# A change to a kernel

A Trainium2 kernel in Tile. Each change is traced through the code before it is run; then its result is given, and at the end why.

## The inputs

From the reference program:

~~~python
kernel_name = 'mk_gnn_preln_d2_gnn_r8_868b84'
~~~

The reference program's inputs, by name, type and shape:

~~~text
x: float32 [10000, 64]
src: int32 [160000]
dst: int32 [160000]
edge_attr_64: float32 [160000, 64]
L0_gnn_encW: float32 [64, 64]
L0_gnn_encb: float32 [64]
L0_gnn_eencW: float32 [64, 64]
L0_gnn_eencb: float32 [64]
L0_gnn_convW1: float32 [4, 64, 128]
L0_gnn_convb1: float32 [4, 128]
L0_gnn_convLnG: float32 [4, 128]
L0_gnn_convLnB: float32 [4, 128]
L0_gnn_convW2: float32 [4, 128, 64]
L0_gnn_convb2: float32 [4, 64]
L0_gnn_t: float32 [4]
L0_gnn_normG: float32 [4, 64]
L0_gnn_normB: float32 [4, 64]
L0_gnn_linW: float32 [64, 64]
L0_gnn_linb: float32 [64]
L1_gnn_WQ: float32 [64, 64]
L1_gnn_bQ: float32 [64]
L1_gnn_WK: float32 [64, 64]
L1_gnn_bK: float32 [64]
L1_gnn_WE: float32 [64, 64]
L1_gnn_bE: float32 [64]
L1_gnn_WV: float32 [64, 64]
L1_gnn_bV: float32 [64]
~~~

## The kernel

This version passes the check below. Parts that the changes do not touch are left out, as marked.

~~~python
from contextlib import ExitStack
import concourse.bass as bass
import concourse.tile as tile
from concourse import mybir
from concourse.bass import ds
from concourse.masks import make_identity, make_upper_triangular
from concourse._compat import with_exitstack
F32 = mybir.dt.float32
BF = mybir.dt.bfloat16
I32 = mybir.dt.int32
AF = mybir.ActivationFunctionType
OP = mybir.AluOpType
AX = mybir.AxisListType
P = 128
NEG = -1.0e30
G = 128
CG = 4
CE = CG * G
@with_exitstack
def kernel_body(ctx: ExitStack, tc: tile.TileContext, a, out):
    nc = tc.nc
    N, D = a["x"].shape
    NE = a["src"].shape[0]
    L = a["L0_gnn_t"].shape[0]
    D2 = 2 * D
    H = 8
    NT = (N + P - 1) // P
    NT2 = NT + NT % 2
    NP = NT * P
# ... lines 30 to 48 stand in the diff
    dram = ctx.enter_context(tc.tile_pool(name="dram", bufs=1, space=bass.MemoryType.DRAM))
    def ps(name, shape, bufs=1):
        return psum.tile(shape, F32, name=name, bufs=bufs)
    def ps_a(shape):
        return ps("z", shape, 3)
    src_s = dram.tile([NE], I32, name="src_s")
    dst_s = dram.tile([NE], I32, name="dst_s")
    ea_s = dram.tile([NE, D], F32, name="ea_s")
    order = dram.tile([NE, 4], I32, name="order")
# ... lines 58 to 64 stand in the diff
    keeps_d = dram.tile([2, HALF], BF, name="keeps_d")
    nc.scalar.preload_act_table_set("natural_log_exp_and_others")
    ident = const.tile([P, P], F32, name="ident")
    make_identity(nc, ident)
    identb = const.tile([P, P], BF, name="identb")
# ... lines 70 to 72 left out
    ones = const.tile([P, P], F32, name="ones")
    nc.vector.memset(ones, 1.0)
    upper = const.tile([P, P], F32, name="upper")
    make_upper_triangular(nc, upper, val=1.0, diag=True)
    iota_row = const.tile([P, P], F32, name="iota_row")
    nc.gpsimd.iota(iota_row, pattern=[[1, P]], base=0, channel_multiplier=0,
                   allow_small_or_imprecise_dtypes=True)
    iota_b = const.tile([P, P], BF, name="iota_b")
# ... lines 81 to 86 stand in the diff
    zero1 = const.tile([P, 1], F32, name="zero1")
    nc.vector.memset(zero1, 0.0)
    neg1 = const.tile([P, 1], F32, name="neg1")
    nc.vector.memset(neg1, NEG)
    empty = const.tile([1, D2 + D], F32, name="empty")
    for h in range(2):
        nc.vector.memset(empty[:, h * D:h * D + 32], 1.0)
        nc.vector.memset(empty[:, h * D + 32:(h + 1) * D], -EPS)
    nc.vector.memset(empty[:, D2:], 0.0)
    nc.sync.dma_start(st0[2 * HALF:2 * HALF + 1, :], empty[:, 0:D2])
    nc.sync.dma_start(st1[2 * HALF:2 * HALF + 1, :], empty[:, D2:])
    def load(name, shape, ap):
        t = const.tile(shape, F32, name=name)
        nc.sync.dma_start(t, ap)
        return t
# ... lines 102 to 107 left out
    XT = nodes.tile([P, NT2 * D], F32, name="XT")
    XIT = nodes.tile([P, NT2 * D], F32, name="XIT")
    XR = XIT.rearrange("p (i d) -> p i d", d=D)
# ... lines 111 to 113 left out
            nc.sync.dma_start(t[s * D:(s + 1) * D, :], v[:, None])
        return t
    def spread_row(name, v):
        return load(name, [P, v.shape[0]], v[None, :].to_broadcast([P, v.shape[0]]))
    encW = twice("encW", a["L0_gnn_encW"])
# ... lines 119 to 158 stand in the diff
        nc.vector.memset(over_half[s * D:(s + 1) * D, s * D:(s + 1) * D], 1.0 / D)
    tcol = load("tcol", [P, L], a["L0_gnn_t"][None, :].to_broadcast([P, L]))
    teps = const.tile([P, L], F32, name="teps")
    nc.vector.tensor_scalar_mul(teps, tcol, EPS)
    linW = twice("linW", a["L0_gnn_linW"])
# ... lines 164 to 166 left out
    DQ = D2 + D
    WKVQ = const.tile([P, 2, DQ], F32, name="WKVQ")
    nc.vector.memset(WKVQ, 0.0)
    bKVQ = const.tile([P, DQ], F32, name="bKVQ")
    for n, to in (("K", slice(0, D2, 2)), ("V", slice(1, D2, 2)), ("Q", slice(D2, DQ))):
        w = twice("W" + n, a["L1_gnn_W" + n])
        for s in range(2):
            nc.vector.tensor_copy(WKVQ[s * D:(s + 1) * D, s, to], w[s * D:(s + 1) * D, s * D:(s + 1) * D])
        nc.vector.tensor_copy(bKVQ[:, to], spread_row("b" + n, a["L1_gnn_b" + n]))
    heads = const.tile([P, P], F32, name="heads")
    nc.vector.tensor_reduce(
        heads[:, 0:P // H], ident.rearrange("p (h d) -> p h d", d=H), AX.X, OP.add)
    nc.vector.tensor_scalar_mul(heads[:, 0:P // H], heads[:, 0:P // H], INV_SQRT_D)
    head_sum = const.tile([P, P], F32, name="head_sum")
    nc.vector.tensor_copy(head_sum.rearrange("p (h d) -> p h d", d=H),
                          heads[:, 0:P // H, None].to_broadcast([P, P // H, H]))
    idxA = const.tile([P, R, KT], I32, name="idxA")
    idxB = const.tile([P, R, KT], I32, name="idxB")
# ... lines 185 to 189 left out
    begins = const.tile([P, NT], I32, name="begins")
    second = const.tile([P, 1], I32, name="second")
    amid = const.tile([P, NT], F32, name="amid")
# ... lines 193 to 197 left out
    def rows(v):
        return v.rearrange("(r w) -> r w", w=W)
    edge = None
# ... lines 201 to 221 left out
    def prepare(src, dst, falls=None):
        with tc.tile_pool(name="marks", bufs=1) as pool:
            prepare_marks(pool, dst, falls)
        with tc.tile_pool(name="cols", bufs=1) as pool:
            prepare_indices(pool, src, dst)
    def prepare_marks(pool, dst, falls):
        near = {}
        for name, sh in (("cur", 0), ("before", -1), ("after", 1)):
# ... lines 230 to 242 left out
            last = MX - 1 if sh > 0 else MX
# ... lines 244 to 278 left out
            pf = ps("dec", [1, 2])
# ... lines 280 to 339 left out
    def place_nodes(pool, cnt, tag):
# ... lines 341 to 350 left out
        before = pool.tile([P, NT], F32, name="nbefore")
        nc.vector.tensor_sub(before, upto, cnt)
        return upto, before
    def rows_of_nodes(pool, ph):
        def t(name):
            return pool.tile([P, NT], F32, name="rn_" + name, bufs=1)
        V = nc.vector
        cnt = t("cnt")
        V.tensor_copy(cnt, ph)
        upto, before = place_nodes(pool, cnt, "ept")
        some = t("some")
        V.tensor_scalar(some, cnt, 0.0, None, op0=OP.is_gt)
        ra, rb, inb = t("ra"), t("rb"), t("inb")
        V.tensor_scalar(inb, before, float(HALF), None, op0=OP.is_ge)
        V.tensor_scalar(ra, upto, float(HALF), 2.0, op0=OP.min, op1=OP.mult)
        V.tensor_scalar_add(ra, ra, -2.0)
        V.tensor_scalar(rb, before, -2.0, float(2 * NE - 1), op0=OP.mult, op1=OP.add)
        V.tensor_sub(rb, rb, ra)
        V.tensor_mul(rb, rb, inb)
        V.tensor_add(ra, ra, rb)
        V.tensor_scalar_add(ra, ra, float(-2 * HALF))
        V.tensor_mul(ra, ra, some)
        V.tensor_scalar_add(ends, ra, float(2 * HALF))
        ba, bb, spare = t("ba"), t("bb"), t("spare")
# ... lines 375 to 381 stand in the diff
        sec = t("sec")
        V.tensor_scalar(sec, bb, sp1, None, op0=OP.subtract)
        V.tensor_mul(sec, sec, amid)
        sec1 = pool.tile([P, 1], F32, name="rn_sec1")
        V.tensor_reduce(sec1, sec, AX.X, OP.add)
        V.tensor_add(second, sec1, sp1)
# ... lines 388 to 429 stand in the diff
        to_table(table, t[:, :n, :], i0, n)
# ... lines 431 to 451 stand in the diff
        unsorted = nc.values_load(flag[0:1, 0:1])
    def sort_edges():
        with tc.tile_pool(name="sort", bufs=1) as sp:
            lower = sp.tile([P, P], F32, name="lower")
            nc.vector.tensor_sub(lower, ones, upper)
            ph = ps("hist", [P, NT])
            for j in range(0, R * KT, 5):
                add_counts(*count(sp, ph, j, j + 5))
            cnt = sp.tile([P, NT], F32, name="cnt")
            nc.vector.tensor_copy(cnt, ph)
            _, free = place_nodes(sp, cnt, "ept")
            eid = sp.tile([P, KT], I32, name="eid")
            nc.gpsimd.iota(eid, pattern=[[P, KT]], base=0, channel_multiplier=1)
            with tc.For_i(0, R, 1) as r:
# ... lines 466 to 468 left out
                with nc.allow_non_contiguous_dma(reason="edges that come in no order"):
                    nc.sync.dma_start(s_c, a["src"][ds(r * W, W)].rearrange("(k p) -> p k", p=P))
                    nc.sync.dma_start(d_c, a["dst"][ds(r * W, W)].rearrange("(k p) -> p k", p=P))
# ... lines 472 to 475 left out
                nc.vector.tensor_scalar_add(eid, eid, float(W))
# ... lines 477 to 479 left out
                for k in range(KT):
# ... lines 481 to 490 left out
                    at = sp.tile([P, 2], F32, name="at", bufs=3)
                    nc.vector.scalar_tensor_tensor(scr, pt[:, 1, :], d_f[:, k:k + 1], lower,
                                                   op0=OP.is_equal, op1=OP.mult, accum_out=at[:, 0:1])
                    pg = ps("lg", [P, NT])
# ... lines 495 to 500 left out
                    ph = ps("dec", [P, NT])
                    nc.tensor.matmul(ph, ol, oh, start=True, stop=True)
                    nc.vector.tensor_add(free, free, ph)
                    nc.gpsimd.indirect_dma_start(
                        out=order, out_offset=bass.IndirectOffsetOnAxis(ap=pos[:, 0:1], axis=0),
                        in_=pay[:, k, :], in_offset=None)
            o_r = sp.tile([R, W, 4], I32, name="o_r")
            nc.sync.dma_start(o_r, order.rearrange("(r w) c -> r w c", w=W))
            for c, to in ((0, dst_s), (1, src_s)):
                o_c = sp.tile([R, W], I32, name="o_c", bufs=2)
                nc.vector.tensor_copy(o_c, o_r[:, :, c])
                nc.sync.dma_start(rows(to), o_c)
            with tc.For_i(0, R, 1) as r:
                pid = sp.tile([P, KT], I32, name="pid", bufs=2)
                with nc.allow_non_contiguous_dma(reason="edges that come in no order"):
                    nc.sync.dma_start(
                        pid, order[ds(r * W, W), 2:3].rearrange("(k p) c -> p (k c)", p=P))
                er = sp.tile([P, KT, D], F32, name="er", bufs=2)
                for k in range(KT):
                    nc.gpsimd.indirect_dma_start(
                        out=er[:, k, :], out_offset=None, in_=a["edge_attr_64"],
                        in_offset=bass.IndirectOffsetOnAxis(ap=pid[:, k:k + 1], axis=0))
                nc.sync.dma_start(ea_s[ds(r * W, W), :].rearrange("(k p) d -> p k d", p=P), er)
    zeros = const.tile([P, 512], F32, name="zeros")
    nc.vector.memset(zeros, 0.0)
    def gather(t, table, idx):
# ... lines 527 to 534 stand in the diff
        ea = edge.tile([P, CE], F32, name="ea", bufs=3)
        nc.sync.dma_start(ea[:, :n * G], eaT[:, cols])
        return ea
    def load_rows(k, ea_rows):
        g0, n, cols = span(k)
        er = edge.tile([P, 2, CG, D], F32, name="er", bufs=3)
        e1 = NE - g0 * G
        nc.sync.dma_start(er[:, 0, :n, :],
                          ea_rows[g0 * G:(g0 + n) * G, :].rearrange("(g p) d -> p g d", p=G))
        nc.sync.dma_start(er[:, 1, :n, :],
                          ea_rows[e1 - n * G:e1, :].rearrange("(g p) d -> p g d", p=G))
        return er
    def turn_rows(k, er):
        g0, n, cols = span(k)
        pt = ps("ept", [P, CE])
        for g in range(n):
            nc.tensor.matmul(pt[:D, g * G:(g + 1) * G], er[:, 0, g, :], ident, start=True, stop=True)
            nc.tensor.matmul(pt[D:, g * G:(g + 1) * G], er[:, 1, n - 1 - g, :], anti,
                             start=True, stop=True)
        ea = edge.tile([P, CE], F32, name="ea", bufs=3)
        nc.scalar.activation(ea[:, :n * G], pt[:, :n * G], AF.Copy)
        nc.sync.dma_start(eaT[:, cols], ea[:, :n * G])
        return ea
    class InOrder:
        def __init__(self):
            self.block, self.last = nc.cur_bb.bb, {}
            self.seen = len(self.block.instructions)
        def __call__(self):
            for ins in self.block.instructions[self.seen:]:
                before = self.last.get(ins.engine)
                if before is not None:
                    tc.add_manual_dep(
                        ins, before.name,
                        mybir.DependencyInfo(mybir.DependencyClass.NoSync, mybir.DependencyReason.DATA),
                        reason="order")
                self.last[ins.engine] = ins
            self.seen = len(self.block.instructions)
    def load_marks(k, rows):
        g0, n, cols = span(k)
# ... lines 574 to 577 left out
    V, S = nc.vector, nc.scalar
    def softmax_layer(l, ea_rows=None):
        prev = {}
        ph = ps("hist", [P, NT]) if ea_rows is not None else None
        per = 9
        if ph is not None:
            numbers = ps("oe", [P, P])
            V.tensor_copy(numbers, iota_row)
        def fetch(k):
            return load_marks(k, ends_d), load_ea(k) if ea_rows is None else load_rows(k, ea_rows)
        def front(k, marks, ea):
            g0, n, cols = span(k)
            m = n * G
            xg = edge.tile([P, CG, 2, D], F32, name="xg", bufs=7)
# ... lines 592 to 599 left out
            lg = ps("lg", [P, CE])
            S.activation(lg[:, :m], z[:, :m], AF.Relu)
            S.activation(lg[:, :m], lg[:, :m], AF.Identity, bias=teps[:, l:l + 1],
                         scale=tcol[:, l:l + 1])
            u = edge.tile([P, CE + 1], F32, name="u")
            last = prev.get("u", neg1)
# ... lines 606 to 609 left out
            up = edge.tile([P, CE], F32, name="up")
# ... lines 611 to 615 left out
        def decay(k, up):
            g0, n, cols = span(k)
            m = n * G
            dec = ps("dec", [P, CE])
# ... lines 620 to 626 left out
        def back(k, z, u, dec, e):
            g0, n, cols = span(k)
            m = n * G
            me = edge.tile([P, CE], F32, name="me", bufs=1)
            V.scalar_tensor_tensor(me[:, :m], z[:, :m], 0.0, e[:, :m], op0=OP.max, op1=OP.mult)
            se = edge.tile([P, CE], F32, name="se")
            V.tensor_tensor_scan(se[:, :m], dec[:, :m], e[:, :m], prev.get("e", zero1),
                                 op0=OP.mult, op1=OP.add)
            sm = edge.tile([P, CE], F32, name="sm")
            V.tensor_tensor_scan(sm[:, :m], dec[:, :m], me[:, :m], prev.get("m", zero1),
                                 op0=OP.mult, op1=OP.add)
            prev["e"], prev["m"] = se[:, m - 1:m], sm[:, m - 1:m]
            if k == NC - 1:
                fin = edge.tile([P, 3], F32, name="fin", bufs=1)
                V.tensor_copy(fin[:, 0:1], u[:, m:m + 1])
                V.tensor_copy(fin[:, 1:2], se[:, m - 1:m])
                V.tensor_copy(fin[:, 2:3], sm[:, m - 1:m])
                pb = ps("oe", [D, 3])
                nc.tensor.matmul(pb, ident[:, D:], fin, start=True, stop=True)
                far = edge.tile([D, 3], F32, name="far", bufs=1)
                V.tensor_copy(far, pb)
                top = edge.tile([D, 4], F32, name="top", bufs=1)
                V.tensor_add(top[:, 0:1], far[:, 0:1], bothneg[:D, :])
                V.tensor_max(top[:, 1:2], top[:, 0:1], fin[:D, 0:1])
                V.tensor_sub(top[:, 2:3], fin[:D, 0:1], top[:, 1:2])
                V.tensor_sub(top[:, 3:4], top[:, 0:1], top[:, 1:2])
                S.activation(top[:, 2:4], top[:, 2:4], AF.Exp)
                for i, t in ((1, se), (2, sm)):
# ... lines 655 to 661 stand in the diff
                "(b e s) (h x) -> s h e b x", e=32, s=2, h=2)
            for q in range(4):
                nc.sync.dma_start(rows_out[q // 2, q % 2],
                                  so[q * 32:(q + 1) * 32, :m // 32].rearrange("p b i c -> p b (i c)"))
        order = InOrder()
        got = [fetch(k) for k in range(2)]
        ea = got[0][1] if ea_rows is None else turn_rows(0, got[0][1])
        held, counts = None, []
        for k in range(NC):
            if k + 2 < NC:
                got.append(fetch(k + 2))
            z, u, up, e = front(k, got[k][0], ea)
            if k + 1 < NC:
                ea = got[k + 1][1] if ea_rows is None else turn_rows(k + 1, got[k + 1][1])
            for c in counts:
                add_counts(*c)
            if counts and counts[-1][-1] == R * KT:
                rows_of_nodes(edge, ph)
            if held is not None:
                back(k - 1, *held)
            held = z, u, decay(k, up), e
# ... lines 683 to 816 stand in the diff
        step = P * 512
        for f in range(0, 2 * HALF * D, step):
            w = min(step, 2 * HALF * D - f) // P
            nc.sync.dma_start(flat[f:f + w * P].rearrange("(p w) -> p w", p=P), zeros[:, :w])
    def attention_layer():
        prev = {}
        def fetch(k):
            g0, n, cols = span(k)
            q = edge.tile([P, CG, 2, D], F32, name="q", tag="er", bufs=3)
            nc.sync.dma_start(
                q[:, :n], qs[2 * g0 * G:2 * (g0 + n) * G, :].rearrange("(g p s) d -> p g s d", p=G, s=2))
            return load_marks(k, keeps_d), q, load_ea(k)
        def ahead(k, keep, q, ea):
            g0, n, cols = span(k)
            m = n * G
            pq = ps("oe", [P, CE])
            for g in range(n):
                nc.tensor.matmul(pq[:, g * G:(g + 1) * G], q[:, g, :, :].rearrange("p s d -> p (s d)"),
                                 ident, start=True, stop=True)
            pe = ps("hist", [P, CE])
            nc.tensor.matmul(pe[:, :m], WE, ea[:, :m], start=True, stop=True)
            qh = edge.tile([P, CE], F32, name="qh", tag="u")
            V.tensor_tensor_scan(qh[:, :m], keep[:, :m], pq[:, :m], prev.get("q", zero1),
                                 op0=OP.mult, op1=OP.add)
            prev["q"] = qh[:, m - 1:m]
            eq = edge.tile([P, CE], F32, name="eq", tag="sm")
            V.scalar_tensor_tensor(eq[:, :m], pe[:, :m], bE, qh[:, :m], op0=OP.add, op1=OP.mult)
            return eq
        def fetch_kv(k):
            g0, n, cols = span(k)
            kvs = []
            for g in range(n):
                if g % 2 == 0:
                    kvs.append(edge.tile([P, 2, 2, D2], F32, name="kv", tag="xg", bufs=7))
# ... lines 851 to 853 left out
        def scores(k, kvs, eq):
            g0, n, cols = span(k)
            m = n * G
            pk = ps_a([P, CE])
            pv = ps_a([P, CE])
            for pt, d0 in ((pk, 0), (pv, 1)):
                for g in range(n):
                    nc.tensor.matmul(pt[:, g * G:(g + 1) * G],
# ... lines 862 to 864 left out
            psc = ps("dec", [P, CE])
            nc.tensor.matmul(psc[:, :m], head_sum, eq[:, :m], start=True, stop=True)
            return pv, psc
        def weights(k, psc):
            m = span(k)[1] * G
            sc = edge.tile([P, CE], F32, name="sc", tag="e")
            V.tensor_scalar(sc[:, :m], psc[:, :m], -5.0, 5.0, op0=OP.max, op1=OP.min)
            S.activation(sc[:, :m], sc[:, :m], AF.Exp)
            return sc
        def back(k, keep, pv, sc):
            g0, n, cols = span(k)
            m = n * G
            wv = ps("lg", [P, CE])
            V.tensor_mul(wv[:, :m], pv[:, :m], sc[:, :m])
            s = edge.tile([P, CE], F32, name="s1", tag="se")
            V.tensor_tensor_scan(s[:, :m], keep[:, :m], wv[:, :m], prev.get("s", zero1),
                                 op0=OP.mult, op1=OP.add)
            prev["s"] = s[:, m - 1:m]
            if k == NC - 1:
                fin = edge.tile([P, 1], F32, name="fin", bufs=1)
                V.tensor_copy(fin, s[:, m - 1:m])
                pb = ps("oe", [D, 1])
# ... lines 887 to 893 stand in the diff
            for q in range(4):
                nc.sync.dma_start(rows_out[q // 2, q % 2], so[q * 32:(q + 1) * 32, :m // 32])
        order = InOrder()
        got = [fetch(k) for k in range(2)]
        made = ahead(0, *got[0])
        held = None
        for k in range(NC):
            kvs = fetch_kv(k)
            if k + 2 < NC:
                got.append(fetch(k + 2))
            pv, psc = scores(k, kvs, made)
            if held is not None:
                back(k - 1, *held)
            held = got[k][0], pv, weights(k, psc)
            if k + 1 < NC:
# ... lines 909 to 914 stand in the diff
        sort_edges()
        prepare(src_s, dst_s)
        with tc.tile_pool(name="edge", bufs=2) as edge:
            softmax_layer(0, ea_s)
    with cmp.Else():
        with tc.tile_pool(name="edge", bufs=2) as edge:
            softmax_layer(0, a["edge_attr_64"])
    edge = ctx.enter_context(tc.tile_pool(name="edge", bufs=2))
    node_layer(0)
    clear_queries()
# ... lines 925 to 935 stand in the diff
        V.tensor_add(g[:, :n, :], g[:, :n, :], XR[:, i0:i0 + n, :])
        full = min(n, NT - 1 - i0)
        if full:
            nc.sync.dma_start(
                out[i0 * P:(i0 + full) * P, :].rearrange("(i p) d -> p i d", p=P), g[:, :full, :])
        if full < n:
            nc.sync.dma_start(out[(NT - 1) * P:, :], g[:LAST, n - 1, :])
# ... lines 943 to 964 left out
~~~

## The check

Each version is built for the chip and then run in the instruction-level simulator with its race detector on. The run must end, and the outputs must be finite and agree with the reference within bounds. A version can fail by a data race, a semaphore race, a deadlock, NaN or inf, wrong values, a read of memory that it has not written, or a refusal by the build. The simulator fills memory that was never written with NaN and refuses most reads of bytes that still belong to an earlier tile. Tile gives a tile its slot at its first write; tiles of one tag take their slots in the order in which the code first writes them, while other ready work may be reordered; a deadlock over slots is found when the kernel is built.

## Change 1, to the kernel above

~~~diff
--- before.py
+++ after.py
@@ -30,19 +30,23 @@
     LAST = N - (NT - 1) * P
     HALF = NE // 2
     NG = HALF // G
-    NC = (NG + CG - 1) // CG
+    chunks = [(g, CG) for g in range(0, NG - 5, CG)] + [(NG - 5, 2), (NG - 3, 2), (NG - 1, 1)]
+    NC = len(chunks)
     W = 1280
     R = NE // W
     KT = W // P
     MW = 4 * CE
     MR = HALF // MW
     MX = HALF - MR * MW
-    assert 2 * NG * G == NE and R * W == NE and R <= P and NT <= P and MR < 64 and 0 < MX < MW
+    assert NG % CG == 1 and 2 * NG * G == NE and R * W == NE and R <= P and NT <= P and MR < 64 and 0 < MX < MW
     EPS = 1e-7
     LN_EPS = 1e-5
     INV_SQRT_D = float(1.0 / (D // H) ** 0.5)
     GRP = 8
     groups = [(i, min(GRP, NT - i)) for i in range(0, NT, GRP)]
+    sizes = [GRP] * ((NT - 15) // GRP) + [6, 4, 2, 3]
+    tapered = [(sum(sizes[:i]), n) for i, n in enumerate(sizes)]
+    assert sum(sizes) == NT
     const = ctx.enter_context(tc.tile_pool(name="const", bufs=1))
     nodes = ctx.enter_context(tc.tile_pool(name="nodes", bufs=1))
     psum = ctx.enter_context(tc.tile_pool(name="psum", bufs=1, space=bass.MemoryType.PSUM))
@@ -58,7 +62,7 @@
     eaT = dram.tile([P, HALF], F32, name="eaT")
     tables = [dram.tile([NP, D], F32, name=f"table{i}") for i in range(L)]
     kv_table = dram.tile([NP, D2], F32, name="kv_table")
-    qs = dram.tile([2 * HALF + P, D], F32, name="qs")
+    qs = dram.tile([2 * HALF + NP + P, D], F32, name="qs")
     st0 = dram.tile([2 * HALF + 1, D2], F32, name="st0")
     st1 = dram.tile([2 * HALF + 1, D], F32, name="st1")
     ends_d = dram.tile([2, HALF], BF, name="ends_d")
@@ -81,6 +85,9 @@
     nc.vector.tensor_copy(iota_b, iota_row)
     pid_f = const.tile([P, 1], F32, name="pid_f")
     nc.gpsimd.iota(pid_f, pattern=[[0, 1]], base=0, channel_multiplier=1,
+                   allow_small_or_imprecise_dtypes=True)
+    spare_row = const.tile([P, NT], F32, name="spare_row")
+    nc.gpsimd.iota(spare_row, pattern=[[P, NT]], base=2 * HALF, channel_multiplier=1,
                    allow_small_or_imprecise_dtypes=True)
     lneps = const.tile([P, 1], F32, name="lneps")
     nc.vector.memset(lneps, LN_EPS)
@@ -119,40 +126,58 @@
     encb = column("encb", a["L0_gnn_encb"])
     eencb = spread_row("eencb", a["L0_gnn_eencb"])
     eencW = twice("eencW", a["L0_gnn_eencW"])
-    W1 = const.tile([P, L, D2], F32, name="W1")
+    W1 = const.tile([P, L, 2, P], F32, name="W1")
+    W2 = const.tile([P, L, 2, P], F32, name="W2")
+    b1r = const.tile([1, L, 2, D], F32, name="b1r")
+    b2r = const.tile([1, L, D], F32, name="b2r")
+    lnG = const.tile([P, L, 2], F32, name="lnG")
+    lnB = const.tile([P, L, 2], F32, name="lnB")
+    normG = const.tile([P, L], F32, name="normG")
+    normB = const.tile([P, L], F32, name="normB")
+    nc.vector.memset(W1, 0.0)
+    nc.vector.memset(W2, 0.0)
+    nc.sync.dma_start(b1r, a["L0_gnn_convb1"].rearrange("l (o h m) -> o l h m", o=1, h=2))
+    nc.sync.dma_start(b2r, a["L0_gnn_convb2"][None, :, :])
+    sides = [slice(s * D, (s + 1) * D) for s in range(2)]
+    for s in sides:
+        for h in range(2):
+            nc.sync.dma_start(W1[s, :, h, s], a["L0_gnn_convW1"][:, :, sides[h]].rearrange("l k m -> k l m"))
+            nc.sync.dma_start(W2[s, :, h, s], a["L0_gnn_convW2"][:, sides[h], :].rearrange("l k m -> k l m"))
+    with nc.allow_non_contiguous_dma(reason="a few vectors, one element per partition"):
+        for s in sides:
+            for t, n in ((lnG, "G"), (lnB, "B")):
+                for h in range(2):
+                    nc.sync.dma_start(t[s, :, h], a["L0_gnn_convLn" + n][:, sides[h]].rearrange("l k -> k l"))
+            for t, n in ((normG, "G"), (normB, "B")):
+                nc.sync.dma_start(t[s, :], a["L0_gnn_norm" + n].rearrange("l k -> k l"))
+    mean = const.tile([P, L, 2], F32, name="mean")
+    for s in sides:
+        v = W1[s, :, :, s]
+        nc.vector.tensor_reduce(mean[s, :, 0], v, AX.XY, OP.add)
+        nc.vector.tensor_scalar_mul(mean[s, :, 0], mean[s, :, 0], 1.0 / D2)
+        for h in range(2):
+            nc.vector.tensor_sub(v[:, :, h, :], v[:, :, h, :], mean[s, :, 0:1].to_broadcast([D, L, D]))
+        v = W2[s, :, :, s]
+        nc.vector.tensor_reduce(mean[s], v, AX.X, OP.add)
+        nc.vector.tensor_scalar_mul(mean[s], mean[s], 1.0 / D)
+        nc.vector.tensor_sub(v, v, mean[s, :, :, None].to_broadcast([D, L, 2, D]))
+    bm = const.tile([1, L, 2], F32, name="bm")
+    nc.vector.tensor_reduce(bm[:, :, 0], b1r, AX.XY, OP.add)
+    nc.vector.tensor_scalar_mul(bm[:, :, 0], bm[:, :, 0], 1.0 / D2)
+    nc.vector.tensor_reduce(bm[:, :, 1], b2r, AX.X, OP.add)
+    nc.vector.tensor_scalar_mul(bm[:, :, 1], bm[:, :, 1], 1.0 / D)
+    br = const.tile([1, L, 3, 2, D], F32, name="br")
     for s in range(2):
-        nc.sync.dma_start(W1[s * D:(s + 1) * D], a["L0_gnn_convW1"].rearrange("l k m -> k l m"))
-    b1r = load("b1r", [1, L, D2], a["L0_gnn_convb1"][None, :, :])
-    with nc.allow_non_contiguous_dma(reason="a few vectors, one element per partition"):
-        lnG = load("lnG", [D2, L], a["L0_gnn_convLnG"].rearrange("l k -> k l"))
-        lnB = load("lnB", [D2, L], a["L0_gnn_convLnB"].rearrange("l k -> k l"))
-        normG = const.tile([P, L], F32, name="normG")
-        normB = const.tile([P, L], F32, name="normB")
-        for s in range(2):
-            for t, n in ((normG, "G"), (normB, "B")):
-                nc.sync.dma_start(t[s * D:(s + 1) * D, :], a["L0_gnn_norm" + n].rearrange("l k -> k l"))
-    W2 = load("W2", [D2, L, D], a["L0_gnn_convW2"].rearrange("l k m -> k l m"))
-    b2r = const.tile([1, L, 2, D], F32, name="b2r")
-    for s in range(2):
-        nc.sync.dma_start(b2r[:, :, s, :], a["L0_gnn_convb2"][None, :, :])
-    mean = const.tile([P, L], F32, name="mean")
-    for t, q, m in ((W1, P, D2), (b1r, 1, D2), (W2, P, D), (b2r, 1, D)):
-        for l in range(L):
-            for v in ([t[:, l, s, :] for s in range(2)] if t is b2r else [t[:, l, :]]):
-                nc.vector.tensor_reduce(mean[:q, l:l + 1], v, AX.X, OP.add)
-                nc.vector.tensor_scalar_mul(mean[:q, l:l + 1], mean[:q, l:l + 1], 1.0 / m)
-                nc.vector.tensor_scalar(v, v, mean[:q, l:l + 1], None, op0=OP.subtract)
-    b1 = const.tile([P, L], F32, name="b1")
-    b2 = const.tile([P, L], F32, name="b2")
-    pb = ps("dec", [P, 2, L])
+        for h in range(2):
+            nc.vector.tensor_sub(br[:, :, h, s, :], b1r[:, :, h, :], bm[:, :, 0:1].to_broadcast([1, L, D]))
+        nc.vector.tensor_sub(br[:, :, 2, s, :], b2r, bm[:, :, 1:2].to_broadcast([1, L, D]))
+    bias = const.tile([P, L, 3], F32, name="bias")
+    pb = ps("dec", [P, L, 3])
     for l in range(L):
-        nc.tensor.matmul(pb[:, 0, l:l + 1], b1r[:, l, :], ones[0:1, 0:1], start=True, stop=True)
-        nc.tensor.matmul(pb[:, 1, l:l + 1], b2r[:, l].rearrange("o s m -> o (s m)"), ones[0:1, 0:1],
-                         start=True, stop=True)
-    nc.vector.tensor_copy(b1, pb[:, 0, :])
-    nc.vector.tensor_copy(b2, pb[:, 1, :])
-    over_all = const.tile([P, P], F32, name="over_all")
-    nc.vector.memset(over_all, 1.0 / D2)
+        for i in range(3):
+            nc.tensor.matmul(pb[:, l, i:i + 1], br[:, l, i].rearrange("o s m -> o (s m)"), ones[0:1, 0:1],
+                             start=True, stop=True)
+    nc.vector.tensor_copy(bias, pb)
     over_half = const.tile([P, P], F32, name="over_half")
     nc.vector.memset(over_half, 0.0)
     for s in range(2):
@@ -375,7 +400,7 @@
         V.tensor_scalar(ba, before, 2.0, None, op0=OP.mult)
         V.tensor_scalar(bb, upto, -2.0, float(2 * NE + 1), op0=OP.mult, op1=OP.add)
         sp1 = pool.tile([P, 1], F32, name="rn_sp1")
-        V.tensor_scalar_add(sp1, pid_f, float(2 * HALF))
+        V.tensor_scalar_add(sp1, pid_f, float(2 * HALF + NP))
         V.tensor_scalar(amid, upto, float(HALF), None, op0=OP.is_gt)
         V.tensor_sub(amid, amid, inb)
         V.tensor_mul(amid, amid, some)
@@ -388,42 +413,43 @@
         V.tensor_sub(bb, bb, ba)
         V.tensor_mul(bb, bb, inb)
         V.tensor_add(ba, ba, bb)
-        V.tensor_scalar(spare, ba, sp1, None, op0=OP.subtract)
+        V.tensor_sub(spare, ba, spare_row)
         V.tensor_mul(spare, spare, some)
-        V.tensor_scalar(begins, spare, sp1, None, op0=OP.add)
+        V.tensor_add(begins, spare, spare_row)
     work = ctx.enter_context(tc.tile_pool(name="work", bufs=1))
     CN = GRP * D
     PN = GRP // 2
-    def root(t, v):
-        nc.scalar.activation(t, v, AF.Ln, bias=lneps)
+    def pairs(n):
+        return (n + 1) // 2
+    def root(t, v, scale=1.0):
+        nc.scalar.activation(t, v, AF.Ln, bias=lneps, scale=scale)
         nc.scalar.activation(t, t, AF.Exp, scale=-0.5)
-    def norm_rows(dst, src, n, name):
-        mv = work.tile([P, GRP, 2], F32, name=name + "_mv", bufs=2)
-        for i in range(n):
-            st = work.tile([P, 6], F32, name=name + "_st", bufs=2)
-            nc.vector.bn_stats(st, src[:, i, :])
-            nc.vector.bn_aggr(mv[:, i, :], st)
-        rs = work.tile([P, GRP], F32, name=name + "_rs", bufs=2)
-        root(rs[:, :n], mv[:, :n, 1])
-        for i in range(n):
-            nc.vector.tensor_scalar(dst[:, i, :], src[:, i, :], mv[:, i, 0:1], rs[:, i:i + 1],
-                                    op0=OP.subtract, op1=OP.mult)
-        if n < GRP:
-            nc.vector.memset(dst[:, n:, :], 0.0)
-    def turn_pairs(rows):
+    def norm_rows(dst, src, n):
+        q = work.tile([P, GRP, D], F32, name="n_q")
+        mv = work.tile([P, 2, GRP], F32, name="n_mv", bufs=2)
+        nc.vector.tensor_reduce(mv[:, 0, :n], src, AX.X, OP.add)
+        nc.vector.tensor_scalar_mul(mv[:, 0, :n], mv[:, 0, :n], 1.0 / D)
+        nc.vector.tensor_sub(dst[:, :n, :], src, mv[:, 0, :n, None].to_broadcast([P, n, D]))
+        nc.scalar.activation(q[:, :n, :], dst[:, :n, :], AF.Square)
+        nc.vector.tensor_reduce(mv[:, 1, :n], q[:, :n, :], AX.X, OP.add)
+        root(mv[:, 1, :n], mv[:, 1, :n], 1.0 / D)
+        nc.vector.tensor_mul(dst[:, :n, :], dst[:, :n, :], mv[:, 1, :n, None].to_broadcast([P, n, D]))
+        if n % 2:
+            nc.vector.memset(dst[:, n, :], 0.0)
+    def turn_pairs(rows, n):
         pt = ps_a([P, PN, P])
-        for j in range(PN):
+        for j in range(pairs(n)):
             nc.tensor.transpose(pt[:, j, :], rows[:, 2 * j:2 * j + 2, :].rearrange("p s d -> p (s d)"), ident)
-        return pt.rearrange("p j n -> p (j n)")
-    def turn_back(cols):
+        return pt.rearrange("p j n -> p (j n)")[:, :pairs(n) * P]
+    def turn_back(cols, n):
         pt = ps_a([P, PN, P])
-        for j in range(PN):
+        for j in range(pairs(n)):
             nc.tensor.transpose(pt[:, j, :], cols[:, j * P:(j + 1) * P], ident)
         return pt.rearrange("p j (s d) -> p (j s) d", s=2)
     def to_table(table, t, i0, n):
         nc.sync.dma_start(table[i0 * P:(i0 + n) * P, :].rearrange("(i p) d -> p i d", p=P), t)
-    def of_group(t, i0):
-        return t[:, i0 * D:i0 * D + CN]
+    def of_group(t, i0, n):
+        return t[:, i0 * D:i0 * D + pairs(n) * P]
     def to_message_table(table, pt, i0, n):
         t = work.tile([P, GRP, D], F32, name="n_row", bufs=2)
         nc.vector.tensor_add(t[:, :n, :], pt[:, :n, :], eencb[:, None, :].to_broadcast([P, n, D]))
@@ -431,21 +457,23 @@
     def load_x(i0, n):
         t = work.tile([P, GRP, D], F32, name="n_x", bufs=2)
         full = min(n, NT - 1 - i0)
-        nc.sync.dma_start(t[:, :full, :],
-                          a["x"][i0 * P:(i0 + full) * P, :].rearrange("(i p) d -> p i d", p=P))
+        if full:
+            nc.sync.dma_start(t[:, :full, :],
+                              a["x"][i0 * P:(i0 + full) * P, :].rearrange("(i p) d -> p i d", p=P))
         if full < n:
             nc.vector.memset(t[:, full, :], 0.0)
             nc.sync.dma_start(t[:LAST, full, :], a["x"][(NT - 1) * P:, :])
         return t
     for i0, n in groups:
+        c = pairs(n) * P
         h = work.tile([P, GRP, D], F32, name="n_h", bufs=2)
-        norm_rows(h, load_x(i0, n), n, "n_a")
+        norm_rows(h, load_x(i0, n)[:, :n, :], n)
         hT = work.tile([P, CN], F32, name="n_hT", bufs=2)
-        nc.scalar.activation(hT, turn_pairs(h), AF.Relu)
+        nc.scalar.activation(hT[:, :c], turn_pairs(h, n), AF.Relu)
         pt = ps("oe", [P, CN])
-        nc.tensor.matmul(pt, encW, hT, start=True, stop=True)
-        nc.scalar.activation(of_group(XIT, i0), pt, AF.Identity, bias=encb)
-        to_message_table(tables[0], turn_back(of_group(XIT, i0)), i0, n)
+        nc.tensor.matmul(pt[:, :c], encW, hT[:, :c], start=True, stop=True)
+        nc.scalar.activation(of_group(XIT, i0, n), pt[:, :c], AF.Identity, bias=encb)
+        to_message_table(tables[0], turn_back(of_group(XIT, i0, n), n), i0, n)
     with tc.tile_pool(name="prep", bufs=1) as prep:
         flag = prep.tile([1, 1], I32, name="flag")
         prepare(a["src"], a["dst"], flag)
@@ -527,8 +555,7 @@
         nc.gpsimd.indirect_dma_start(out=t, out_offset=None, in_=table,
                                      in_offset=bass.IndirectOffsetOnAxis(ap=idx, axis=0))
     def span(k):
-        g0 = k * CG
-        n = min(CG, NG - g0)
+        g0, n = chunks[k]
         return g0, n, slice(g0 * G, (g0 + n) * G)
     def load_ea(k):
         g0, n, cols = span(k)
@@ -655,7 +682,7 @@
                     V.tensor_mul(far[:, i:i + 1], far[:, i:i + 1], top[:, 3:4])
                     V.scalar_tensor_tensor(t[:D, m - 1:m], fin[:D, i:i + 1], top[:, 2:3],
                                            far[:, i:i + 1], op0=OP.mult, op1=OP.add)
-            so = edge.tile([P, CE // 32, 2, 32], F32, name="so", bufs=2)
+            so = edge.tile([P, CE // 32, 2, 32], F32, name="so", bufs=3)
             for i, t in ((0, se), (1, sm)):
                 V.transpose(so[:, :m // 32, i, :], t[:, :m].rearrange("p (b e) -> p b e", e=32))
             rows_out = st0[2 * g0 * G:2 * (g0 + n) * G, :].rearrange(
@@ -683,134 +710,166 @@
             counts = history(k)
             order()
         back(NC - 1, *held)
+        order()
     def node_layer(l):
         last = l + 1 == L
-        NG2 = len(groups)
-        it = [{} for _ in groups]
-        halves = [slice(s * D, (s + 1) * D) for s in range(2)]
+        NG2 = len(tapered)
+        it = [{} for _ in tapered]
         order = InOrder()
-        def fetch(g):
-            i0, n = groups[g]
-            t = edge.tile([P, GRP, D2], F32, name="n_g", tag="so", bufs=2)
+        def stage(f):
+            def at(g):
+                if 0 <= g < NG2:
+                    i0, n = tapered[g]
+                    f(it[g], g, i0, n, pairs(n) * P)
+            return at
+        @stage
+        def fetch(my, g, i0, n, c):
+            my["g"] = t = edge.tile([P, GRP, D2], F32, name="n_g", tag="so", bufs=3)
             for i in range(n):
                 gather(t[:, i, :], st0, ends[:, i0 + i:i0 + i + 1])
-            if n < GRP:
-                V.memset(t[:, n:, :], 1.0)
-            it[g]["g"] = t
-        def divide(g):
-            t = it[g]["g"].rearrange("p n (h i c) -> p n h i c", h=2, i=2)
-            h = work.tile([P, GRP, D], F32, name="n_h", bufs=2)
-            V.reciprocal(t[:, :, :, 0, :], t[:, :, :, 0, :])
-            V.tensor_mul(h.rearrange("p n (h c) -> p n h c", h=2), t[:, :, :, 1, :], t[:, :, :, 0, :])
-            it[g]["h"] = h
-        def enter(g):
-            pt = turn_pairs(it[g]["h"])
+            if n % 2:
+                V.memset(t[:, n, :], 1.0)
+            if last:
+                my["x"] = load_x(i0, n)
+        @stage
+        def divide(my, g, i0, n, c):
+            q = 2 * pairs(n)
+            t = my["g"][:, :q].rearrange("p n (h i c) -> p n h i c", h=2, i=2)
+            my["h"] = h = work.tile([P, GRP, D], F32, name="n_h", bufs=2)
+            S.activation(t[:, :, :, 0, :], t[:, :, :, 0, :], AF.Ln)
+            S.activation(t[:, :, :, 0, :], t[:, :, :, 0, :], AF.Exp, scale=-1.0)
+            V.tensor_mul(h[:, :q, :].rearrange("p n (h c) -> p n h c", h=2), t[:, :, :, 1, :], t[:, :, :, 0, :])
+        @stage
+        def enter(my, g, i0, n, c):
+            pt = turn_pairs(my["h"], n)
             hT = work.tile([P, CN], F32, name="n_hT", bufs=2)
-            V.scalar_tensor_tensor(hT, pt, EPS, of_group(XIT, groups[g][0]), op0=OP.add, op1=OP.add)
-            it[g]["hT"] = hT
-        def widen(g):
-            hT = it[g]["hT"]
-            it[g]["w"], it[g]["sq"] = [], []
-            for s in range(2):
-                pt = ps(("lg", "ept")[s], [P, CN])
-                nc.tensor.matmul(pt, W1[halves[s], l, :], hT[halves[s], :], start=True, stop=True)
-                it[g]["w"].append(pt)
-            for s in range(2):
-                sq = edge.tile([P, CN], F32, name="n_sq", tag="up")
-                S.activation(sq, it[g]["w"][s], AF.Square, bias=b1[:, l:l + 1])
-                it[g]["sq"].append(sq)
-        def spans(g):
-            it[g]["v"] = []
-            for s in range(2):
-                pv = ps(("dec", "hist")[s], [P, CN])
-                nc.tensor.matmul(pv, over_all, it[g]["sq"][s], start=True, stop=True)
-                it[g]["v"].append(pv)
-        def norm_wide(g):
-            it[g]["y"] = []
-            for s in range(2):
-                r = edge.tile([P, CN], F32, name="n_r", tag="e")
-                root(r, it[g]["v"][s])
-                y = work.tile([P, CN], F32, name="n_y", bufs=4)
-                V.scalar_tensor_tensor(y, it[g]["w"][s], b1[:, l:l + 1], r, op0=OP.add, op1=OP.mult)
-                it[g]["y"].append(y)
-            for y in it[g]["y"]:
-                S.activation(y, y, AF.Relu, bias=lnB[:, l:l + 1], scale=lnG[:, l:l + 1])
-        def narrow(g):
-            if last:
-                it[g]["x"] = load_x(*groups[g])
-            pt = ps("oe", [P, CN])
-            for s in range(2):
-                nc.tensor.matmul(pt[halves[s], :], W2[:, l, :], it[g]["y"][s], start=True, stop=True)
-            x = of_group(XT, groups[g][0])
+            V.scalar_tensor_tensor(hT[:, :c], pt, EPS, of_group(XIT, i0, n), op0=OP.add, op1=OP.add)
+            my["hT"] = hT[:, :c]
+        @stage
+        def widen(my, g, i0, n, c):
+            my["w"] = []
+            for h in range(2):
+                pt = ps((("lg", "ept"), ("dec", "hist"))[g % 2][h], [P, CN])[:, :c]
+                nc.tensor.matmul(pt, W1[:, l, h, :], my["hT"], start=True, stop=True)
+                my["w"].append(pt)
+        @stage
+        def squares(my, g, i0, n, c):
+            my["sq"] = []
+            for h in range(2):
+                sq = edge.tile([P, CN], F32, name="n_sq", tag="up")[:, :c]
+                S.activation(sq, my["w"][h], AF.Square, bias=bias[:, l, h:h + 1])
+                my["sq"].append(sq)
+        @stage
+        def spans(my, g, i0, n, c):
+            my["v"] = pv = ps_a([P, CN])[:, :c]
+            for h in range(2):
+                nc.tensor.matmul(pv, over_half, my["sq"][h], start=(h == 0), stop=(h == 1))
+        @stage
+        def root_wide(my, g, i0, n, c):
+            my["r"] = r = edge.tile([P, CN], F32, name="n_r", tag="e")[:, :c]
+            root(r, my["v"], 0.5)
+        @stage
+        def norm_wide(my, g, i0, n, c):
+            my["y"] = []
+            for h in range(2):
+                y = work.tile([P, CN], F32, name="n_y", bufs=4)[:, :c]
+                V.scalar_tensor_tensor(y, my["w"][h], bias[:, l, h:h + 1], my["r"], op0=OP.add, op1=OP.mult)
+                my["y"].append(y)
+            for h, y in enumerate(my["y"]):
+                S.activation(y, y, AF.Relu, bias=lnB[:, l, h:h + 1], scale=lnG[:, l, h:h + 1])
+        @stage
+        def narrow(my, g, i0, n, c):
+            pt = ps("oe", [P, CN])[:, :c]
+            for h in range(2):
+                nc.tensor.matmul(pt, W2[:, l, h, :], my["y"][h], start=(h == 0), stop=(h == 1))
+            x = of_group(XT, i0, n)
             if l == 0:
-                V.tensor_scalar(x, pt, b2[:, l:l + 1], None, op0=OP.add)
+                V.tensor_scalar(x, pt, bias[:, l, 2:3], None, op0=OP.add)
             else:
-                V.scalar_tensor_tensor(x, pt, b2[:, l:l + 1], x, op0=OP.add, op1=OP.add)
-            sq = edge.tile([P, CN], F32, name="n_sx", tag="me", bufs=1)
-            S.activation(sq, x, AF.Square)
-            it[g]["sx"] = sq
-        def norm_narrow(g):
-            pt = ps_a([P, CN])
-            nc.tensor.matmul(pt, over_half, it[g]["sx"], start=True, stop=True)
-            r = edge.tile([P, CN], F32, name="n_rx", bufs=1)
-            root(r, pt)
-            i0 = groups[g][0]
+                V.scalar_tensor_tensor(x, pt, bias[:, l, 2:3], x, op0=OP.add, op1=OP.add)
+        @stage
+        def square(my, g, i0, n, c):
+            my["sx"] = sq = edge.tile([P, CN], F32, name="n_sx", tag="me", bufs=1)[:, :c]
+            S.activation(sq, of_group(XT, i0, n), AF.Square)
+        @stage
+        def span_narrow(my, g, i0, n, c):
+            my["v"] = pv = ps_a([P, CN])[:, :c]
+            nc.tensor.matmul(pv, over_half, my["sx"], start=True, stop=True)
+        @stage
+        def root_narrow(my, g, i0, n, c):
+            my["r"] = r = edge.tile([P, CN], F32, name="n_rx", bufs=1)[:, :c]
+            root(r, my["v"])
+        @stage
+        def norm_narrow(my, g, i0, n, c):
+            my["e"] = h = (work.tile([P, CN], F32, name="n_e", bufs=2)[:, :c] if last
+                           else of_group(XIT, i0, n))
+            V.tensor_mul(h, of_group(XT, i0, n), my["r"])
+        @stage
+        def relu_narrow(my, g, i0, n, c):
             k = 0 if last else l + 1
-            if last:
-                h = work.tile([P, CN], F32, name="n_e", bufs=2)
-            else:
-                h = of_group(XIT, i0)
-            V.tensor_mul(h, of_group(XT, i0), r)
-            S.activation(h, h, AF.Relu, bias=normB[:, k:k + 1], scale=normG[:, k:k + 1])
-            it[g]["e"] = h
-        def leave(g):
-            i0, n = groups[g]
+            S.activation(my["e"], my["e"], AF.Relu, bias=normB[:, k:k + 1], scale=normG[:, k:k + 1])
+        @stage
+        def back(my, g, i0, n, c):
             if not last:
-                to_message_table(tables[l + 1], turn_back(it[g]["e"]), i0, n)
+                my["b"] = turn_back(my["e"], n)
                 return
-            x = it[g]["x"]
+            pt = ps_a([P, PN, P])
+            for j in range(pairs(n)):
+                nc.tensor.matmul(pt[:, j, :], my["e"][:, j * P:(j + 1) * P], linW, start=True, stop=True)
+            my["b"] = pt.rearrange("p j (s d) -> p (j s) d", s=2)
+        @stage
+        def leave(my, g, i0, n, c):
+            if not last:
+                to_message_table(tables[l + 1], my["b"], i0, n)
+                return
+            x = my["x"]
             V.tensor_add(x[:, :n, :], x[:, :n, :], linb[:, None, :].to_broadcast([P, n, D]))
-            pt = ps_a([P, PN, P])
-            for j in range(PN):
-                nc.tensor.matmul(pt[:, j, :], it[g]["e"][:, j * P:(j + 1) * P], linW, start=True, stop=True)
-            V.tensor_add(XR[:, i0:i0 + n, :], x[:, :n, :],
-                         pt.rearrange("p j (s d) -> p (j s) d", s=2)[:, :n, :])
-        def project(g):
-            i0, n = groups[g]
+            V.tensor_add(XR[:, i0:i0 + n, :], x[:, :n, :], my["b"][:, :n, :])
+        @stage
+        def project(my, g, i0, n, c):
             h = edge.tile([P, GRP, D], F32, name="n_k", tag="u")
-            norm_rows(h, XR[:, i0:i0 + n, :], n, "n_a")
-            hT = edge.tile([P, CN], F32, name="n_kT", tag="u")
-            S.activation(hT, turn_pairs(h), AF.Relu)
-            kvq = work.tile([P, GRP, DQ], F32, name="n_kvq")
-            for j in range(PN):
+            norm_rows(h, XR[:, i0:i0 + n, :], n)
+            hT = edge.tile([P, CN], F32, name="n_kT", tag="u")[:, :c]
+            S.activation(hT, turn_pairs(h, n), AF.Relu)
+            for j in range(pairs(n)):
+                kvq = edge.tile([P, 2, DQ], F32, name="n_kvq", tag="xg", bufs=7)
                 pt = ps_a([P, 2, DQ])
                 nc.tensor.matmul(pt, hT[:, j * P:(j + 1) * P], WKVQ, start=True, stop=True)
-                V.tensor_add(kvq[:, 2 * j:2 * j + 2, :], pt, bKVQ[:, None, :].to_broadcast([P, 2, DQ]))
-            to_table(kv_table, kvq[:, :n, 0:D2], i0, n)
-            for i in range(n):
-                nc.gpsimd.indirect_dma_start(
-                    out=qs, out_offset=bass.IndirectOffsetOnAxis(ap=begins[:, i0 + i:i0 + i + 1], axis=0),
-                    in_=kvq[:, i, D2:], in_offset=None)
-                V.scalar_tensor_tensor(mq, kvq[:, i, D2:], amid[:, i0 + i:i0 + i + 1], mq,
-                                       op0=OP.mult, op1=OP.add)
-        def at(i, stage):
-            if 0 <= i < NG2:
-                stage(i)
-        fetch(0)
+                V.tensor_add(kvq, pt, bKVQ[:, None, :].to_broadcast([P, 2, DQ]))
+                q = min(2, n - 2 * j)
+                to_table(kv_table, kvq[:, :q, 0:D2], i0 + 2 * j, q)
+                for i in range(q):
+                    k = i0 + 2 * j + i
+                    put = nc.gpsimd.indirect_dma_start(
+                        out=qs, out_offset=bass.IndirectOffsetOnAxis(ap=begins[:, k:k + 1], axis=0),
+                        in_=kvq[:, i, D2:], in_offset=None)
+                    tc.declare_no_dep(put.ins, group="queries", reason="rows of their own")
+                    tc.add_to_no_dep_group("queries", put.ins)
+                    puts.append(put.ins)
+                    V.scalar_tensor_tensor(mq, kvq[:, i, D2:], amid[:, k:k + 1], mq,
+                                           op0=OP.mult, op1=OP.add)
+        for g in range(3):
+            fetch(g)
         divide(0)
-        fetch(1)
         for i in range(NG2 + (4 if last else 3)):
-            at(i - 1, widen)
-            at(i, enter)
-            at(i - 3, norm_narrow)
-            at(i + 1, divide)
-            at(i + 2, fetch)
-            at(i - 1, spans)
-            at(i - 1, norm_wide)
-            at(i - 2, narrow)
+            span_narrow(i - 3)
+            widen(i - 1)
+            root_narrow(i - 3)
+            squares(i - 1)
+            norm_narrow(i - 3)
+            narrow(i - 2)
+            enter(i)
+            spans(i - 1)
+            relu_narrow(i - 3)
+            square(i - 2)
+            divide(i + 1)
+            back(i - 3)
+            root_wide(i - 1)
+            leave(i - 3)
+            norm_wide(i - 1)
+            fetch(i + 3)
             if last:
-                at(i - 4, project)
-            at(i - 3, leave)
+                project(i - 4)
         order()
     def clear_queries():
         flat = qs.rearrange("e d -> (e d)")
@@ -887,7 +946,7 @@
                 nc.tensor.matmul(pb, ident[:, D:], fin, start=True, stop=True)
                 V.scalar_tensor_tensor(s[:D, m - 1:m], pb, both[:D, :], fin[:D, :],
                                        op0=OP.mult, op1=OP.add)
-            so = edge.tile([P, CE // 32, 32], F32, name="so1", tag="so", bufs=2)
+            so = edge.tile([P, CE // 32, 32], F32, name="so1", tag="so", bufs=3)
             V.transpose(so[:, :m // 32, :], s[:, :m].rearrange("p (b e) -> p b e", e=32))
             rows_out = st1[2 * g0 * G:2 * (g0 + n) * G, :].rearrange(
                 "(b e s) (h c) -> s h e b c", e=32, s=2, h=2)
@@ -909,6 +968,8 @@
                 made = ahead(k + 1, *got[k + 1])
             order()
         back(NC - 1, *held)
+        order()
+    puts = []
     mq = const.tile([P, D], F32, name="mq")
     nc.vector.memset(mq, 0.0)
     with tc.If(unsorted > 0) as cmp:
@@ -925,11 +986,16 @@
     for l in range(1, L):
         softmax_layer(l)
         node_layer(l)
-    nc.gpsimd.indirect_dma_start(
+    put = nc.gpsimd.indirect_dma_start(
         out=qs, out_offset=bass.IndirectOffsetOnAxis(ap=second[:, 0:1], axis=0),
         in_=mq, in_offset=None)
+    for p in puts:
+        tc.add_manual_dep(
+            put.ins, p.name,
+            mybir.DependencyInfo(mybir.DependencyClass.Sync, mybir.DependencyReason.DATA),
+            reason="all queries")
     attention_layer()
-    for i0, n in groups:
+    for i0, n in tapered:
         g = work.tile([P, GRP, D], F32, name="n_h", bufs=2)
         for i in range(n):
             gather(g[:, i, :], st1, ends[:, i0 + i:i0 + i + 1])
~~~

### Trace

1. The diff in order.
 - `chunks` replaces the `min(CG, ...)` spans, and `tapered` replaces `groups` in the node layers and the last loop.
 - `qs` grows by NP rows, and `spare_row` gives each node without edges its own row.
 - W1 and W2 become block-diagonal [P, L, 2, P]. Biases move to `br`/`bias` through the PSUM tag `dec`, and `over_all` goes.
 - `norm_rows`, `turn_pairs`, `turn_back` and `of_group` take n. `load_x` gains `if full:`.
 - Tag `so` goes from 2 to 3 bufs, and `order()` is added after the last `back`.
 - `node_layer` becomes 16 stages, with `load_x` moved from `narrow` to `fetch`, three groups ahead. `kvq` moves to tag `xg`, bufs 7.
 - The scatters into `qs` join a no-dep group, and the last scatter takes a manual dep on each.

2. Chunks. The assertion gives NG = 4q+1. `range(0, NG - 5, 4)` covers 0 to 4q-4 in steps of 4, so q-1 chunks end at NG-5. Then (NG-5, 2), (NG-3, 2) and (NG-1, 1) cover the remaining 5. Every group is covered once.

3. Weights. Are the zero blocks of W1 written? `nc.vector.memset(W1, 0.0)` fills the tile, and the DMAs then write `W1[s, :, h, s]`. The mean is taken over both halves (AX.XY, 2·64 = 128 values) and scaled by 1/D2. The variance is `over_half` (1/64) accumulated over h, then `root(r, my["v"], 0.5)`, which gives 1/128. `start=(h == 0)` opens the PSUM group and h=1 adds to it, matching the skill's PSUM page on accumulation flags. `bias` is [P, L, 3], and `pb` has the same shape in one bank. The arithmetic agrees.

4. `qs` rows. Can two scatters in the no-dep group meet? Nodes with edges get their run's first row. A node without edges gets 2·HALF + p + 128·i, at most 2·HALF + NP - 1. `sp1` then starts at 2·HALF + NP, and `qs` has 2·HALF + NP + P rows. The rows are distinct and in bounds. Does the attention read wait for all of them? The last scatter takes a Sync dep on each entry of `puts`, and `attention_layer` reads `qs` after that write. The Trainium skill's DMA page says only the completion semaphore orders two DMAs, and a Sync dep supplies that wait. This closes.

5. PSUM in `node_layer`. The tags z (3), oe, lg, ept, dec and hist make eight banks. In iteration i the z tiles are: span_narrow, read by root_narrow; enter, read at once; spans, read by root_wide; back, read by leave. At most two are live across another's first write. The widen tiles alternate lg/ept with dec/hist by g parity, and `norm_wide(i - 1)` reads them in the same iteration. No cycle there.

6. SBUF tags within the stages. `n_sx` (1 buf) is written by `square(i - 2)` and read by `span_narrow` at the top of the next iteration, before the next `square`. `n_y` (4) is written at the end of i and read by `narrow` in i+1. `n_h`, `n_hT` and `up` each have their reader ahead of the reuse. `so` (3): fetch(0..2) fill three slots; divide(0) reads the first before the loop, and `fetch(3)` in i=0 reuses it. That holds.

7. Tag `n_x`: `t = work.tile([P, GRP, D], F32, name="n_x", bufs=2)`. In the last layer `fetch` now does `my["x"] = load_x(i0, n)`. The last reads are in `leave`: `V.tensor_add(x[:, :n, :], ...)` and `V.tensor_add(XR..., x[:, :n, :], my["b"]...)`. Group g is fetched in iteration g-3 (or before the loop) and left in iteration g+3. How many are live at once? Before the loop: x0, x1, x2. By i=0: x3. `leave(0)` comes only in i=3. So the code writes several tiles ahead of the first release, and there are two slots.

8. Does this only stall, with the load waiting on the sync queue? The load of x2 needs x0's slot, so it waits for `leave(0)` on the vector queue in i=3. Up to there the vector work needs gathers (gpsimd), matmuls and activations, none of them behind sync in this layer. So that early wait alone resolves, and x2 arrives late.

9. Is there a write of an `n_x` tile on the vector queue itself? In `load_x`: `if full < n: nc.vector.memset(t[:, full, :], 0.0)`. For the last tapered group n = 3 and i0 = NT-3, so full = min(3, 2) = 2 and the memset exists. Let Z = NG2-1. It is emitted by `fetch(Z)` in iteration Z-3 (before the loop if Z<3; `sizes` has at least four entries, so Z ≥ 3). Tile xZ is the second after x(Z-2), so with two slots it needs x(Z-2) released. That release follows `leave(Z-2)`, vector instructions of iteration (Z-2)+3 = Z+1, four iterations later.

10. Could the scheduler take `leave(Z-2)` ahead of the memset? `order = InOrder()` opens the layer and `order()` closes it after the loop. It walks the block's instructions and adds for each a dep on the previous instruction of its engine. The memset and `leave(Z-2)` are both on vector, so the chain puts `leave(Z-2)` after the memset. The memset needs the slot that `leave(Z-2)` frees. The cycle is closed.

11. A second ring. In iteration i, `fetch(i + 3)` precedes `project(i - 4)`, so on sync the kv_table writes of project(0) (i=4) come behind the load of x7, if there are that many groups. That load waits for `leave(5)` in i=8. project(0) and project(1) use eight `kvq` tiles against 7 bufs, so the eighth `V.tensor_add(kvq, ...)` in i=5 waits for a kv_table write behind x7. This too is a cycle, given eight groups.

12. The old code loaded x in `narrow`, one iteration before `leave`, so two slots sufficed. The node setup loop consumes each x at once, so it is unaffected.

13. Weighing: the chunks, weights, scatter rows and PSUM rotation hold. The `n_x` cycle of steps 7 to 10 occurs on every schedule in the last layer and needs no data values, and the slot allocation meets it while the kernel is being built. The forecast is a deadlock over the slots of `n_x`.

Verdict before the run: it deadlocks (chance of passing: 4 in 100).

### Result

The version deadlocked.

~~~text
DeadlockException: Deadlock detected!
Tile n_x_65071 (needed by I-65072, InstDMACopy from kernel.py::461) is waiting for a slot of tag 'n_x' (without tag= or offset=, a tile's tag is its name) of pool 'work' (bufs=2); all of that tag's slots are held by n_x_64949, n_x_65007.
Tile n_kvq_65431 (needed by I-65434, InstTensorTensor from kernel.py::838) is waiting for a slot of tag 'xg' of pool 'edge' (bufs=7); all of that tag's slots are held by n_kvq_65249, n_kvq_65262, n_kvq_65275, n_kvq_65288, n_kvq_65392, n_kvq_65405, n_kvq_65418.
If the tiles on a line above must be live at the same time, raise bufs= for their tag or give some of them another tag.
  line 1028, in kernel: nc, arrays = build(inputs)
  line 1023, in build: with tile.TileContext(nc) as tc:
~~~

## Trying a fix

Steps 7 to 10 found it: `n_x_65071` is a third load, the two slots of `work` being held by `n_x_64949` and `n_x_65007`. The xg line, `n_kvq_65431` behind seven held tiles, fits the ring of step 11. A repair can bring each load back near its `leave`, so that two tiles suffice without more SBUF.

~~~diff
--- before.py
+++ after.py
@@ -730,6 +730,4 @@
             if n % 2:
                 V.memset(t[:, n, :], 1.0)
-            if last:
-                my["x"] = load_x(i0, n)
         @stage
         def divide(my, g, i0, n, c):
@@ -780,4 +778,6 @@
         @stage
         def narrow(my, g, i0, n, c):
+            if last:
+                my["x"] = load_x(i0, n)
             pt = ps("oe", [P, CN])[:, :c]
             for h in range(2):
~~~

`narrow(i - 2)` loads one tile while `leave(i - 3)` still owes its reads, so two are live; the load reuses the tile that `leave(i - 4)` released an iteration earlier, also for the memset. The sync queue then holds no load ahead of its release, so kv_table writes drain and `kvq` slots return. No tile is added. What remains is a fault that the early stop hid, in values, PSUM sharing or the undeclared order of the scatters. Chance of passing: 85 in 100.

The patched version passed the check.

The run confirms that the slot wait is gone and that no hidden fault shows; it was not run on a chip. The patch cures the fault and adds no order. It gives up the load of `x` three groups ahead.

"Steps 7 to 10 found it" is false: their ring turns on a `V.memset`, while the message names a DMA copy and the eighth `n_kvq`, the ring of step 11. "a third load" is false of the layer: `x5` is likely.

## Why change 1 failed

The rule comes from the stated slot behaviour and the code. Tag `n_x` has two slots, and `InOrder` chains each engine's instructions in written order.

`fetch(g)` loads x in iteration g-3, but the last reader, `leave(g)`, comes in g+3. On sync the loads x2 to x7 stand before the kv_table writes of `project(0)` in i=4. x2, x3 and x4 get slots after `leave(0)`, `leave(1)` and `leave(2)`, in i=3, 4 and 5. x5 needs `leave(3)` in i=6, which vector reaches only after `project(1)` in i=5.

With full groups, `project(0)` and `project(1)` make 4 + 4 `n_kvq` tiles against bufs=7. The eighth `V.tensor_add(kvq, ...)` needs a slot whose `to_table(kv_table, ...)` stands behind x5's load on sync, which closes the ring.

Before the change `narrow(g)` loaded x after `leave(g-2)` had been written, so each slot was released by earlier instructions.

On a chip. The build stops while the instructions are being ordered, so no program exists and nothing reaches a chip.

The trace in hindsight. The forecast was right. The outcome was mainly argued from another ring: steps 9 and 10 use the `V.memset` of the last group, while step 11, ranked second, holds the reported ring of sync loads and `xg` slots.

Step 13 is false in "the slot allocation meets it", said of steps 7 to 10. Seven `n_kvq` tiles held put vector in i=5, likely before that memset.

Step 1's "16 stages" is a miscount: seventeen functions carry `@stage`, with `project` among them. Step 5's list of z tiles leaves out the two kinds that `project` writes in the last layer.

The memset ring holds by the code but was not run alone. The patched version has neither ring.

To carry over. When a load is moved to an earlier pipeline stage under a per-engine order chain, count the tiles live from the new stage to the last reader against bufs. Then check which later writes on the same DMA queue free another tag's slots that the reader's engine needs.
